# A change to a kernel

A Trainium2 kernel in raw Bass. Each change is traced through the code before it is run; then its result is given, and at the end why.

## The inputs

From the reference program:

~~~python
kernel_name = 'mk_gnn_ffn_d2_gnn_r8_885b67'
~~~

The reference program's inputs, by name, type and shape:

~~~text
x: float32 [6250, 256]
src: int32 [200000]
dst: int32 [200000]
L0_gnn_W: float32 [256, 256]
L0_gnn_b: float32 [256]
L0_ffn_W_fx: float32 [256, 512]
L0_ffn_b_fx: float32 [512]
L0_ffn_W_x: float32 [256, 512]
L0_ffn_b_x: float32 [512]
L0_ffn_W_slice: float32 [64, 64]
L0_ffn_b_slice: float32 [64]
L0_ffn_W_q: float32 [64, 64]
L0_ffn_W_k: float32 [64, 64]
L0_ffn_W_v: float32 [64, 64]
L0_ffn_W_out: float32 [512, 256]
L0_ffn_b_out: float32 [256]
L0_ffn_temperature: float32 [1, 8, 1, 1]
L1_gnn_Wl1: float32 [256, 256]
L1_gnn_Wr1: float32 [256, 256]
L1_gnn_b1: float32 [256]
L1_gnn_Wlin1: float32 [256, 256]
L1_gnn_blin1: float32 [256]
L1_gnn_Wl2: float32 [256, 256]
L1_gnn_Wr2: float32 [256, 256]
L1_gnn_b2: float32 [256]
L1_gnn_Wlin2: float32 [256, 256]
L1_gnn_blin2: float32 [256]
L1_ffn_gate_w: float32 [256, 8]
L1_ffn_gate_b: float32 [8]
L1_ffn_w1: float32 [8, 256, 1024]
L1_ffn_b1: float32 [8, 1024]
L1_ffn_w2: float32 [8, 1024, 256]
L1_ffn_b2: float32 [8, 256]
~~~

## The kernel

This version passes the check below. Parts that the changes do not touch are left out, as marked.

~~~python
import struct
from contextlib import ExitStack
import numpy as np
import concourse.bass as bass
from concourse import mybir
fp32 = mybir.dt.float32
fp32r = mybir.dt.float32r
bf16 = mybir.dt.bfloat16
i32 = mybir.dt.int32
ALU = mybir.AluOpType
ACT = mybir.ActivationFunctionType
AX = mybir.AxisListType
P = 128
N = 6250
D = 256
E = 200000
NB = -(-N // P)
LAST = N - (NB - 1) * P
KD = D // P
EPS = 1e-5
# ... lines 21 to 28 left out
BLKS = COLS // P
assert LANES * HELD == E and HELD % 64 == 0 and HELD <= COLS
TILES = NSLAB + NSLAB % 2
UNITS = TILES // 2
# ... lines 33 to 50 left out
class Own:
    def __init__(self, eng, sem):
        self.eng, self.sem, self.at, self.k = eng, sem, 0, 0
    def loop(self, at):
        self.at, self.k = at, 0
    def __call__(self, ins):
        self.k += 1
        ins.then_inc(self.sem, 1)
        self.eng.wait_ge(self.sem, self.at + self.k)
def ring(eng, n, body, ways=2, peel=1):
# ... lines 61 to 69 left out
def pairs(eng, n, body):
    ring(eng, n, body)
def moments(nc, step, stats, mv, var):
# ... lines 73 to 79 left out
    step(nc.vector.tensor_tensor(var[:, :], var[:, :], mv[:, 1, :], ALU.add))
    step(nc.vector.tensor_scalar(var[:, :], var[:, :], 1 / n2, None, ALU.mult))
class Core:
    def __init__(self, nc, ctx, ins, out):
        self.nc, self.ctx, self.ins, self.out = nc, ctx, ins, out
        self.sems = []
        self.ident = self.sb(ctx, "ident", [P, P], fp32)
        self.valid = self.sb(ctx, "valid", [P, NB], fp32)
        self.eps = self.sb(ctx, "eps", [P, 1], fp32)
        self.deg = self.sb(ctx, "deg", [P, 2, NB], fp32)
        self.dinv = self.sb(ctx, "dinv", [P, NB], fp32)
        self.stats = self.sb(ctx, "stats", [P, NB, 6], fp32)
# ... lines 92 to 94 left out
        self.x1, self.x2, self.rest, self.h1, self.x3 = map(scratch, ("x1", "x2", "rest", "h1", "x3"))
# ... lines 96 to 99 left out
    def sb(self, ctx, name, shape, dt):
        return ctx.enter_context(self.nc.sbuf_tensor(name, shape, dt))
    def ps(self, ctx, name, shape, dt=fp32):
        return ctx.enter_context(self.nc.psum_tensor(name, shape, dt))
    def sem(self, name):
        s = self.nc.alloc_semaphore(name)
        self.sems.append(s)
        return s
    def done(self):
        self.nc.clear_and_free_semaphores(self.sems)
        self.nc.all_engine_barrier()
        self.sems = []
def counts_slab(k, slab, b0, b1):
    v = k.counts[0:COUNTS, :].rearrange("(g p h w) o -> g p h (w o)", g=NSLAB, p=P, h=SH)
# ... lines 114 to 213 stand in the diff
        node = k.sb(c, "node", [LANES, 2, HELD], i32)
        low = k.sb(c, "low", [LANES, HELD], i32)
        bucket = k.sb(c, "bucket", [LANES, 2, HELD], i32)
        lane = k.sb(c, "lane", [P, 2], i32)
# ... lines 218 to 225 stand in the diff
        half = lambda v, q: v.rearrange("p (h q n) -> p h q n", h=2, q=2)[:, :, q, :]
        def sides(v, q, m):
            v = v[:, q * COLS // 2:(q + 1) * COLS // 2]
            d = 1 << (m - 1)
# ... lines 230 to 232 left out
            w = v.rearrange("p (x r a l) -> p x r a l", r=2, a=2, l=d)
            return [[w[:, :, r, i, :] for i in range(2)] for r in range(2)]
        with nc.Block() as block:
            @block.sync
# ... lines 237 to 248 stand in the diff
                tt, ts, stt = nc.vector.tensor_tensor, nc.vector.tensor_scalar, nc.vector.scalar_tensor_tensor
                def exchange(lo, hi, a, b):
                    tt(lo, a, b, ALU.min).then_inc(own, 1)
                    step.k += 1
# ... lines 253 to 261 left out
                step(ts(sign[:, :], lane[:, 0:1], -2.0, 1.0, ALU.mult, ALU.add))
                nc.vector.memset(key[:, 0, :], lost)
                nc.vector.memset(key[:, 1, :], lost)
# ... lines 265 to 268 left out
                step(ts(bucket[:, 0, :], bucket[:, 0, :], float(TILES), float(HIGH), ALU.mult, ALU.add))
                step(tt(bucket[:, 0, :], bucket[:, 0, :], bucket[:, 1, :], ALU.add))
                step(ts(bucket[:, 0, :], bucket[:, 0, :], 15, None, ALU.logical_shift_left))
                step(ts(low[:, :], src, P - 1, 8, ALU.bitwise_and, ALU.logical_shift_left))
                step(tt(bucket[:, 0, :], bucket[:, 0, :], low[:, :], ALU.bitwise_or))
                step(ts(low[:, :], dst, SW - 1, None, ALU.bitwise_and))
                step(tt(bucket[:, 0, :], bucket[:, 0, :], low[:, :], ALU.bitwise_or))
                step(ts(key[0:LANES, 0, 0:HELD], bucket[:, 0, :].bitcast(fp32), sign[0:LANES, 0:1], None, ALU.mult))
                at = 0
                size = 2
                while size <= COLS:
                    n = HELD if size <= 64 else HELD // 512 * 512 if size <= 512 else COLS
                    s = size // 2
                    while s:
                        a, b = apart(key[:, at, 0:n], s)
                        lo, hi = apart(key[:, 1 - at, 0:n], s)
                        if size == COLS and s == 1:
                            for cols in (slice(0, COLS // 2), slice(COLS // 2, COLS)):
                                exchange(*apart(key[:, 1 - at, cols], 1), *apart(key[:, at, cols], 1))
                                dve.sem_inc(lanes_sorted, 1)
                        else:
                            exchange(lo, hi, a, b[:, :, ::-1] if s == size // 2 and s > 1 else b)
                        at = 1 - at
                        s //= 2
                    size *= 2
                assert at == 0
                def first_across(m, q):
                    dve.wait_ge(side_ready, 4 * (m - 1) + q + 1)
                    old, new = sides(pT[:, :], q, m), sides(turned[:, 0, :], q, m)
                    kept = side[:, q, :].rearrange("p (r n) -> p r n", r=len(old))
                    for r in range(len(old)):
                        x = old[r][1 if r else 0]
                        y = kept[:, r, :].rearrange("p (x l) -> p x l", l=1 << (m - 1))
                        tt(new[r][0], x, y, ALU.min).then_inc(own, 1)
                        tt(new[r][1], x, y, ALU.max).then_inc(own, 1)
                        step.k += 2
                    dve.wait_ge(own, step.k)
                for m in range(1, 8):
                    for q in range(2):
                        first_across(m, q)
                    if m == 1:
                        dve.sem_inc(across_sorted, 2)
                    for i in range(1, m):
# ... lines 312 to 315 left out
                        else:
                            for q in range(2):
                                exchange(*apart_half(now, q, d), *apart_half(was, q, d))
                                dve.sem_inc(across_sorted, 1)
                    for q in range(2):
                        dve.wait_ge(side_ready, 4 * (m - 1) + q + 3)
                        old, new = half(pB[:, :], q), half(key[:, 0, :], q)
# ... lines 323 to 325 left out
                    while s > 1:
                        exchange(*apart(key[:, 1 - at, :], s), *apart(key[:, at, :], s))
                        at = 1 - at
                        s //= 2
                    assert at == 1
                    for cols in (slice(0, COLS // 2), slice(COLS // 2, COLS)):
                        exchange(*apart(key[:, 0, cols], 1), *apart(key[:, 1, cols], 1))
# ... lines 333 to 339 stand in the diff
                        old = sides(pT[:, :], q, m)
                        kept = side[:, q, :].rearrange("p (r n) -> p r n", r=len(old))
                        for r in range(len(old)):
                            last = nc.scalar.mul(kept[:, r, :].rearrange("p (x l) -> p x l", l=1 << (m - 1)),
                                                 old[r][0 if r else 1], -1.0)
                        last.then_inc(side_ready, 1)
                    for q in range(2):
                        act.wait_ge(back_in, 2 * (m - 1) + q + 1)
# ... lines 348 to 354 stand in the diff
                            last = nc.tensor.transpose(pT[:, b * P:(b + 1) * P], key[:, 0, b * P:(b + 1) * P], k.ident[:, :])
                        last.then_inc(across_in, 1)
                    for q in range(2):
                        pe.wait_ge(across_sorted, 2 * (m - 1) + q + 1)
                        for b in (b for b in range(BLKS) if b // (BLKS // 4) % 2 == q):
                            last = nc.tensor.transpose(pB[:, b * P:(b + 1) * P], turned[:, (m - 1) % 2, b * P:(b + 1) * P],
                                                       k.ident[:, :])
                        last.then_inc(back_in, 1)
def stage_steps(k, key):
    nc = k.nc
    PARTS = [(q, min(q + 8, NG)) for q in range(0, NG, 8)]
    with ExitStack() as c:
        ones = k.sb(c, "ones", [P, P], bf16)
# ... lines 368 to 370 left out
        base = k.sb(c, "base", [P, BLKS], fp32)
        top = k.sb(c, "top", [P, BLKS], i32)
        beta = k.sb(c, "beta", [P, BLKS], fp32)
        after = k.sb(c, "after", [P, BLKS], fp32)
# ... lines 375 to 386 left out
        with ExitStack() as c1:
            pC = k.ps(c1, "uC", [P, 6, 512])
            pE = k.ps(c1, "uE", [P, 2, 512])
            consts, pown, own, masks_made, masks_used, crow_made, col_made, idx_made, got_in = map(k.sem, (
                "u_consts", "u_pown", "u_own", "u_masks_made", "u_masks_used", "u_crow_made", "u_col_made",
                "u_idx_made", "u_got_in"))
            with nc.Block() as block:
                @block.gpsimd
                def _(pool):
# ... lines 396 to 403 left out
                    step(pool.affine_select(out=identb[:, :], in_=identb[:, :], compare_op=ALU.not_equal, fill=1.0,
                                            base=0, pattern=[[-1, P]], channel_multiplier=1))
# ... lines 406 to 413 left out
                def _(dve):
# ... lines 415 to 422 left out
                    for t in range(BLKS):
                        if t >= 2:
                            dve.wait_ge(masks_used, t - 1)
                        ts(mask[:, t % 2, :], irow[:, :], after[:, t:t + 1], None, ALU.is_ge).then_inc(masks_made, 1)
                        ts(omask[:, t % 2, :], orow[:, :], beta[:, t:t + 1], None, ALU.is_ge).then_inc(masks_made, 1)
# ... lines 428 to 434 left out
                    dve.sem_inc(idx_made, 1)
# ... lines 436 to 463 left out
        with ExitStack() as c1:
            pL = [k.ps(c1, f"uL{i}", [P, 2, 8, P], bf16) for i in range(len(PARTS))]
            own2, lows_made, lows_in = map(k.sem, ("u_own2", "u_lows_made", "u_lows_in"))
            with nc.Block() as block:
                @block.vector
                def _(dve):
                    step = Own(dve, own2)
                    tt, ts, stt = nc.vector.tensor_tensor, nc.vector.tensor_scalar, nc.vector.scalar_tensor_tensor
                    for lo, hi in PARTS:
# ... lines 473 to 482 left out
                        dve.sem_inc(lows_made, 1)
                @block.tensor
                def _(pe):
                    for i, (lo, hi) in enumerate(PARTS):
                        pe.wait_ge(lows_made, i + 1)
                        for j in range(2):
                            for g in range(lo, hi):
                                last = nc.tensor.transpose(pL[i][:, j, g - lo, :], lows[:, j, g * P:(g + 1) * P], identb[:, :])
                        last.then_inc(lows_in, 1)
                @block.scalar
                def _(act):
                    for i, (lo, hi) in enumerate(PARTS):
                        act.wait_ge(lows_in, i + 1)
                        n = (hi - lo) * P
                        for j in range(2):
                            nc.scalar.copy(k.twice[:, j, lo * P:hi * P, :], pL[i][:, j, 0:hi - lo, :].rearrange(
                                "p g n -> p (g n)").unsqueeze(2).to_broadcast([P, n, 2]))
def stage_tally(k, limit):
    nc = k.nc
    with ExitStack() as c:
# ... lines 503 to 508 left out
        junk = k.sb(c, "junk", [P, 2, UNITS], fp32)
# ... lines 510 to 512 left out
        (consts, cleared, hot_ready, stepped, taken, summed, own, deg_ready, top_ready, inbox_zeroed) = map(k.sem, (
            "v_consts", "v_cleared", "v_hot_ready", "v_stepped", "v_taken", "v_summed", "v_own", "v_deg_ready",
            "v_top_ready", "v_inbox_zeroed"))
        line_out = [k.sem(f"v_line_out{i}") for i in range(2)]
# ... lines 517 to 519 left out
        with nc.Block() as block:
            @block.sync
            def _(sp):
                def body(i, par, _):
                    sp.wait_ge(taken, UNITS * i + UNITS)
                    sp.dma_start(by_block[:, i, :, :], line[:, par, 0:NSLAB, :]).then_inc(line_out[par], 16)
                    if isinstance(i, int) and i == 1:
                        sp.wait_ge(consts, 1)
                        rows = k.inbox[0:EX * ROWS, :].rearrange("(p q r) d -> p q (r d)", p=P, q=8)
                        for q in range(8):
                            sp.dma_start(rows[:, q, :], blank[:, :]).then_inc(inbox_zeroed, 16)
# ... lines 531 to 535 left out
            def _(pool):
                pool.iota(ramp[:, :], [[1, SW + 2]], base=0, channel_multiplier=0, allow_small_or_imprecise_dtypes=True)
                pool.memset(blank[:, :], 0.0)
                pool.memset(nought[:, :], 0.0)
                pool.drain().then_inc(consts, 1)
                pool.wait_ge(deg_ready, 1)
                pool.partition_all_reduce(tops[:, 1:2], tops[:, 0:1], P, bass.bass_isa.ReduceOp.max).then_inc(top_ready, 1)
# ... lines 543 to 564 left out
            def _(act):
# ... lines 566 to 569 left out
                def line_of(i, par, t, first):
# ... lines 571 to 573 left out
                    for u in range(UNITS):
                        n = 2 if u < UNITS - 1 else 1
                        act.wait_ge(stepped, until[u])
                        nc.scalar.activation(line[:, par, 2 * u:2 * u + n, :].rearrange("p a n -> p (a n)"),
                                             acc[:, (first + u) % 8, 0:n * SW], ACT.Relu,
                                             accum_out=parts[:, par, u:u + 1]).then_inc(taken, 1)
# ... lines 580 to 582 left out
                    nc.scalar.activation(junk[:, par, :], parts[:, par, :], ACT.Relu,
                                         accum_out=k.deg[:, 0, bass.ds(i, 1)]).then_inc(summed, 1)
                def body(i, at, t):
                    line_of(i, at % 2, 4 * t + at // 2, at * UNITS)
# ... lines 587 to 604 left out
def stage_scale(k, h, m_parts):
    nc = k.nc
    deg1, root_ready, dinv_ready, hi_ready, own = map(k.sem, ("s_deg1", "s_root", "s_dinv", "s_hi", "s_own"))
# ... lines 608 to 621 left out
        def _(act):
            act.preload_act_table(ACT.Sqrt)
            act.wait_ge(deg1, 1)
            nc.scalar.activation(k.dinv[:, :], k.dinv[:, :], ACT.Sqrt).then_inc(root_ready, 1)
            act.wait_ge(dinv_ready, 1)
            for i in range(NB):
                nc.scalar.mul(m_parts[:, i, 0, :], h[:, i, :], k.dinv[:, i:i + 1]).then_inc(hi_ready, 1)
def stage_sum_out(k, m_parts, rows):
    nc = k.nc
    Q = 4
    groups = [list(range(q, min(q + Q, NB))) for q in range(0, NB, Q)]
# ... lines 633 to 643 left out
    with ExitStack() as c:
# ... lines 645 to 648 left out
        pT = [k.ps(c, f"cT{i}", [P, Q, P]) for i in range(Q + 1)]
# ... lines 650 to 653 left out
        t_done, act_out, dve_out, lo_out, mm_done, sum_used, new_ready, own = map(k.sem, (
# ... lines 655 to 661 left out
        with nc.Block() as block:
            @block.sync
            def _(sp):
                def body(i, par, _):
                    if not isinstance(i, int) or i >= 2:
                        sp.wait_ge(t_done, NQ * (i - 1))
                    sp.dma_start(rows[par][:, :, :], by_block[:, i, :, :]).then_inc(rows_in[par], 16)
                pairs(sp, NB, body)
# ... lines 670 to 678 left out
                def body(i, par, _):
                    pool.wait_ge(new_ready, i + 1)
                    pool.dma_start(k.x1[bass.ts(i, P), :], new[:, par, :]).then_inc(new_out[par], 16)
                    if not (isinstance(i, int) and i >= NB - 2):
                        load(i + 2, par)
# ... lines 684 to 733 left out
            def _(act):
                def body(i, par, _):
                    for q in range(0, NQ, 2):
                        act.wait_ge(t_done, number(i, q))
                        used(act, i, q)
                        nc.scalar.copy(turned[place(q)][:, 0:len(groups[q]), :],
                                       pT[place(q)][:, 0:len(groups[q]), :]).then_inc(act_out, 1)
                pairs(act, NB, body)
            @block.tensor
            def _(pe):
                many = pe.value_load(k.many[0:1, 0:1], min_val=0, max_val=1)
                def rows_body(large):
# ... lines 746 to 752 left out
                    def turn(i, par, q):
# ... lines 754 to 790 left out
def stage_slice(k):
    nc = k.nc
    PT = HG // P
    with ExitStack() as c:
        x = k.sb(c, "d_x", [P, NB, D], fp32)
        wT = k.sb(c, "d_wT", [P, NB, PT, P], fp32)
        mv = k.sb(c, "d_mv", [P, 2, NB], fp32)
        sd = k.sb(c, "d_sd", [P, NB], fp32)
        rstd = k.sb(c, "d_rstd", [P, NB], fp32)
# ... lines 800 to 805 left out
        sums = k.sb(c, "d_sums", [P, PT, D + 1], fp32)
        var_ready, sd_ready, own, w_in = map(k.sem, ("d_var", "d_sd", "d_own", "d_w_in"))
        NW = 8
        with ExitStack() as c1:
# ... lines 810 to 817 left out
            xnT = k.sb(c1, "d_xnT", [P, 2, KD, P], fp32)
# ... lines 819 to 826 left out
            pT = k.ps(c1, "dT", [P, KD, P])
# ... lines 828 to 833 left out
            x_in = [k.sem(f"d_x_in{i}") for i in range(2)]
            with nc.Block() as block:
# ... lines 836 to 857 left out
                def _(dve):
# ... lines 859 to 878 left out
                    def norm(i, w):
                        if not isinstance(i, int) or i >= 4:
                            dve.wait_ge(st_done, i - 3)
                        ts(xa[:, w, 0:D], x[:, i, :], mv[:, 0, bass.ts(i, 1)], rstd[:, bass.ts(i, 1)],
                           ALU.subtract, ALU.mult)
                        nc.vector.tensor_copy(xa[:, w, D:D + 1], k.valid[:, bass.ts(i, 1)]).then_inc(xn_ready, 1)
# ... lines 885 to 905 left out
                    def body(i, w, _):
                        step.loop(before + 3 * i)
                        if not (isinstance(i, int) and i >= NB - 1):
                            shift(i + 1, (w + 1) % 2)
                        total(i, w % 2)
                        if not (isinstance(i, int) and i >= NB - 3):
                            norm(i + 3, (w + 3) % 4)
# ... lines 913 to 917 left out
                def _(act):
# ... lines 919 to 921 left out
                    def turn(i, par):
                        act.wait_ge(t_done, i + 1)
                        if not isinstance(i, int) or i >= 2:
                            act.wait_ge(l_ready, i - 1)
                        nc.scalar.copy(xnT[:, par, :, :], pT[:, :, :]).then_inc(xnT_ready, 1)
# ... lines 927 to 938 left out
                    def body(i, par, _):
                        if not (isinstance(i, int) and i >= NB - 1):
                            exps(i + 1, 1 - par)
                        if not (isinstance(i, int) and i >= NB - 3):
                            turn(i + 3, 1 - par)
                        store(i)
                    pairs(act, NB, body)
                @block.gpsimd
                def _(pool):
                    def body(i, par, _):
                        pool.wait_ge(sums_done, i + 1)
                        if not isinstance(i, int) or i >= 2:
                            pool.wait_ge(w_done, i - 1)
                        nc.gpsimd.tensor_tensor(sw[:, par, :].rearrange("p (h g) -> p h g", h=H), ex[:, par, :, :],
                                                rs[:, par, :].unsqueeze(2).to_broadcast([P, H, G]), ALU.mult
                                                ).then_inc(sw_ready, 1)
                    pairs(pool, NB, body)
                @block.tensor
                def _(pe):
# ... lines 958 to 966 left out
                    def turn(i, w):
                        pe.wait_ge(xn_ready, i + 1)
                        if not isinstance(i, int) or i:
                            pe.wait_ge(xnT_ready, i)
                        for t in range(KD):
                            last = nc.tensor.transpose(pT[:, t, :], xa[:, w, t * P:(t + 1) * P], k.ident[:, :])
                        last.then_inc(t_done, 1)
# ... lines 974 to 1061 left out
                def _(act):
                    act.wait_ge(other_done, 5)
                    nc.scalar.activation(att[:, :, :], att[:, :, :], ACT.Exp, scale=float(C) ** -0.5).then_inc(other_done, 1)
# ... lines 1065 to 1112 left out
                def _(act):
                    def body(i, par, _):
                        if not isinstance(i, int) or i >= 2:
                            act.wait_ge(o_ready, i - 1)
                        nc.scalar.copy(st[:, par, :, :], wT[:, i, :, :]).then_inc(st_ready, 1)
                    pairs(act, NB, body)
# ... lines 1119 to 1143 left out
                def _(sp):
                    for q in range(7):
                        bs = slice(q * NB // 7, (q + 1) * NB // 7)
                        sp.wait_ge(x_done, bs.stop)
                        sp.dma_start(k.x2.rearrange("(b p) d -> p b d", p=P)[:, bs, :], x[:, bs, :]).then_inc(x_out, 16)
                    sp.wait_ge(x_out, 16 * 7)
def stage_project(k, n, source, u_parts, rest):
    nc = k.nc
    PB = 7
# ... lines 1153 to 1155 left out
    with ExitStack() as c:
# ... lines 1157 to 1163 left out
        mv = k.sb(c, f"p{n}_mv", [P, 2, NB], fp32)
        sd = k.sb(c, f"p{n}_sd", [P, NB], fp32)
        rstd = k.sb(c, f"p{n}_rstd", [P, NB], fp32)
        pT = [k.ps(c, f"p{n}T{i}", [P, KD, P]) for i in range(2)]
# ... lines 1168 to 1170 left out
        w_in, w_ready, var_ready, sd_ready, rstd_ready, row_ready, rest_ready, t_done, xT_ready, u_done, hi_ready, u_used, own = (
# ... lines 1172 to 1175 left out
        with nc.Block() as block:
# ... lines 1177 to 1262 left out
            def _(pe):
                def turn(i):
# ... lines 1265 to 1287 left out
def stage_mean_in(k, n, u_parts, rest, result):
# ... lines 1289 to 1291 left out
    with ExitStack() as c:
# ... lines 1293 to 1306 left out
        own, sum_used, mixed, seen_ready, seen_used = (
            k.sem(f"f{n}_{m}") for m in ("own", "sum_used", "mixed", "seen_ready", "seen_used"))
# ... lines 1309 to 1327 left out
            def _(pool):
                def body(g, par, t):
                    pool.wait_ge(mixed, g + 1)
                    pool.dma_start(slab_rows(result, g, width(g)), mix[:, par, 0:width(g), :]).then_inc(stored[par], 16)
                pairs(pool, NSLAB, body)
                pool.wait_ge(stored[0], 16 * ((NSLAB + 1) // 2))
                pool.wait_ge(stored[1], 16 * (NSLAB // 2))
# ... lines 1335 to 1444 left out
def stage_route(k, x3, tok, where, weight):
    nc = k.nc
    with ExitStack() as c:
        mv = k.sb(c, "g_mv", [P, 2, NB], fp32)
        sd = k.sb(c, "g_sd", [P, NB], fp32)
        rstd = k.sb(c, "g_rstd", [P, NB], fp32)
# ... lines 1451 to 1462 left out
        ones = k.sb(c, "g_ones", [P, P], fp32)
        pT = [k.ps(c, f"gT{i}", [P, KD, P]) for i in range(2)]
# ... lines 1465 to 1470 left out
        with nc.Block() as block:
            @block.sync
            def _(sp):
                sp.dma_start(x3[:, :, :], k.x3.rearrange("(b p) d -> p b d", p=P)).then_inc(x_in, 16)
                sp.dma_start(gw[:, :, :], k.ins["L1_ffn_gate_w"].rearrange("(t p) n -> p t n", p=P)).then_inc(w_in, 16)
                sp.dma_start(gb[:, :], row(k.ins["L1_ffn_gate_b"])).then_inc(w_in, 16)
            @block.gpsimd
            def _(pool):
# ... lines 1479 to 1483 left out
                step(pool.affine_select(out=upto[:, :], in_=upto[:, :], compare_op=ALU.is_ge, fill=0.0, base=0,
                                        pattern=[[1, P]], channel_multiplier=-1))
                pool.sem_inc(consts, 1)
                def body(i, par, _):
                    pool.wait_ge(tn_ready, i + 1)
                    pool.tensor_copy(tok[:, i, :], tn[:, par, :]).then_inc(stored, 1)
                pairs(pool, NB, body)
            @block.vector
            def _(dve):
# ... lines 1493 to 1500 left out
                def norm(i, par, _):
                    if not isinstance(i, int) or i >= 2:
                        dve.wait_ge(t_done, i - 1)
                        dve.wait_ge(stored, i - 1)
                    ts(tn[:, par, :], x3[:, i, :], mv[:, 0, bass.ts(i, 1)], rstd[:, bass.ts(i, 1)],
                       ALU.subtract, ALU.mult).then_inc(tn_ready, 1)
# ... lines 1507 to 1556 left out
                def body(i, par, _):
                    act.wait_ge(t_done, i + 1)
                    if not isinstance(i, int) or i >= 2:
                        act.wait_ge(g_done, i - 1)
                    nc.scalar.copy(tT[:, par, :, :], pT[par][:, :, :]).then_inc(tT_ready, 1)
# ... lines 1562 to 1565 left out
            def _(pe):
                pe.wait_ge(w_in, 32)
                def turn(i, par):
                    pe.wait_ge(tn_ready, i + 1)
                    if not isinstance(i, int) or i >= 2:
                        pe.wait_ge(tT_ready, i - 1)
                    for t in range(KD):
                        last = nc.tensor.transpose(pT[par][:, t, :], tn[:, par, t * P:(t + 1) * P], k.ident[:, :])
                    last.then_inc(t_done, 1)
# ... lines 1575 to 1593 left out
        def _(pool):
            for b in range(NB):
                n = P if b < NB - 1 else LAST
                pool.indirect_dma_start(out=k.inbox[:, :], out_offset=bass.IndirectOffsetOnAxis(ap=where[0:n, 0, b:b + 1], axis=0),
                                        in_=tok[0:n, b, :], in_offset=None).then_inc(sent, 16)
            pool.wait_ge(sent, 16 * NB)
def stage_experts(k, weight):
# ... lines 1601 to 1608 left out
    SLOTS = 4
    TERMS = ((0, 0), (0, 1), (1, 0))
    with ExitStack() as c:
# ... lines 1612 to 1626 left out
        pT = [k.ps(c, f"hT{i}", [P, KD, P]) for i in range(2)]
        pH = [k.ps(c, f"hH{i}", [P, 512]) for i in range(SLOTS)]
# ... lines 1629 to 1638 left out
        with nc.Block() as block:
# ... lines 1640 to 1663 left out
                def body(e, par, _):
                    if not (isinstance(e, int) and e == EX - 1):
                        split(e + 1, 1 - par)
                    pool.wait_ge(y_ready, TT * e + TT)
                    pool.dma_start(k.outbox.rearrange("(e t p) d -> p e t d", e=EX, p=P)[:, e, :, :], y[:, :, :]
                                   ).then_inc(y_out, 16)
# ... lines 1670 to 1675 left out
            def _(dve):
# ... lines 1677 to 1680 left out
                def split_rows(e, first=0):
                    for q in range(TT):
                        dve.wait_ge(t_done, TT * e + q + 1)
                        after(dve, h_done, NH * e)
                        nc.vector.tensor_copy(rT[:, 0, :, q, :], pT[q % 2][:, :, :]).then_inc(rhi_ready, 1)
# ... lines 1686 to 1691 left out
                def body(e, par, _):
                    for f in range(FT):
                        for j, (lo, hi) in enumerate(SPLIT):
                            n = 2 * f + j
                            dve.wait_ge(hi_ready, NH * e + n + 1)
                            tt(hT[:, 1, f, lo:hi], mid[:, n % SLOTS, 0:hi - lo], hT[:, 0, f, lo:hi].bitcast(fp32),
                               ALU.subtract).then_inc(h_ready, 1)
# ... lines 1699 to 1715 left out
                nc.vector.tensor_scalar(nils[:, 2:3], nils[:, 0:1], 0.0, None, ALU.not_equal).then_inc(nil_ready, 1)
# ... lines 1717 to 1719 left out
            def _(act):
                act.preload_act_table(ACT.Relu)
                def first_parts(e, par):
                    act.wait_ge(w_in, 32 * e + 32)
                    for raw, w in ((raw1, w1), (raw2, w2)):
                        nc.scalar.copy(w[par][:, 0, :, :], raw[:, :, :]).then_inc(whi_ready, 1)
                first_parts(0, 0)
                def body(e, par, t):
                    act.wait_ge(b1_in[par], 16 * t + 16)
                    after(act, y_done, TT * e)
                    def hidden(n):
                        f, (lo, hi) = n // 2, SPLIT[n % 2]
                        act.wait_ge(h_done, NH * e + n + 1)
                        after(act, h_ready, NH * e + n + 1 - SLOTS)
                        nc.scalar.activation(mid[:, n % SLOTS, 0:hi - lo], pH[n % SLOTS][:, 0:hi - lo], ACT.Relu,
                                             bias=b1[par][:, f:f + 1]).then_inc(mid_ready, 1)
                    hidden(0)
                    for n in range(NH):
# ... lines 1738 to 1741 left out
                        nc.scalar.copy(hT[:, 0, f, lo:hi], mid[:, n % SLOTS, 0:hi - lo]).then_inc(hi_ready, 1)
# ... lines 1743 to 1746 left out
            def _(pe):
                def turn(e):
                    pe.wait_ge(rows_in, 16 * e + 16)
                    for q in range(TT):
                        after(pe, rT_ready, TT * e + q - 1)
                        for t in range(KD):
                            last = nc.tensor.transpose(pT[q % 2][:, t, :], rows[:, q, t * P:(t + 1) * P], k.ident[:, :])
                        last.then_inc(t_done, 1)
                turn(0)
                def body(e, par, t_):
# ... lines 1757 to 1759 left out
                    for f in range(FT):
                        for j, (lo, hi) in enumerate(SPLIT):
# ... lines 1762 to 1769 left out
                            last.then_inc(h_done, 1)
# ... lines 1771 to 1783 left out
def stage_return(k, where, weight):
    nc = k.nc
    with ExitStack() as c:
        PB = 7
# ... lines 1788 to 1791 left out
        fetched = [k.sem(f"i_fetched{i}") for i in range(NB // PB)]
        padded, x_in, weighted, own, ready, stored = map(k.sem, ("i_padded", "i_x_in", "i_weighted", "i_own", "i_ready", "i_stored"))
        assert NB % PB == 0
        with nc.Block() as block:
            @block.gpsimd
            def _(pool):
                pool.memset(tok[:, NB - 1, :], 0.0).then_inc(padded, 1)
                for b in range(NB):
# ... lines 1800 to 1802 left out
                    pool.indirect_dma_start(out=tok[0:n, b, :], out_offset=None, in_=k.outbox[:, :],
                                            in_offset=bass.IndirectOffsetOnAxis(ap=where[0:n, 1, b:b + 1], axis=0)
                                            ).then_inc(fetched[b // PB], 16)
            @block.vector
            def _(dve):
# ... lines 1808 to 1810 left out
                dve.wait_ge(x_in, 16)
                odd_found = dve.value_load(k.odd[0:1, 0:1], min_val=0, max_val=1)
                with dve.If(odd_found < 1):
                    for q in range(NB // PB):
                        dve.wait_ge(weighted, PB * (q + 1))
                        bs = slice(q * PB, (q + 1) * PB)
                        tt(x3[:, bs, :], x3[:, bs, :], tok[:, bs, :], ALU.add).then_inc(ready, 1)
                with dve.If(odd_found > 0):
                    for q in range(NB // PB):
                        dve.wait_ge(weighted, PB * (q + 1))
                        bs = slice(q * PB, (q + 1) * PB)
                        y = tok[:, bs, :]
                        r, o = rest[:, q % 2, :, :], odd[:, q % 2, :, :]
                        step(ts(o, y, 0.0, 0.0, ALU.mult, ALU.not_equal))
                        step(ts(r, y, 10000.0, -10000.0, ALU.min, ALU.max))
                        step(nc.vector.copy_predicated(y, o, r))
                        step(tt(o, y, y, ALU.not_equal))
# ... lines 1828 to 1830 left out
            def _(act):
                for q in range(NB // PB):
                    act.wait_ge(fetched[q], 16 * PB)
                    for b in range(q * PB, (q + 1) * PB):
                        nc.scalar.mul(tok[:, b, :], tok[:, b, :], weight[:, b:b + 1]).then_inc(weighted, 1)
            @block.sync
            def _(sp):
                sp.dma_start(x3[:, :, :], k.x3.rearrange("(b p) d -> p b d", p=P)).then_inc(x_in, 16)
                whole = k.out[0:(NB - 1) * P, :].rearrange("(b p) d -> p b d", p=P)
                for q in range(NB // PB):
                    sp.wait_ge(ready, q + 1)
                    hi = min((q + 1) * PB, NB - 1)
                    sp.dma_start(whole[:, q * PB:hi, :], x3[:, q * PB:hi, :]).then_inc(stored, 16)
                sp.dma_start(k.out[(NB - 1) * P:N, :], x3[0:LAST, NB - 1, :]).then_inc(stored, 16)
                sp.wait_ge(stored, 16 * (NB // PB + 1))
def program(nc, ins, out, limit=EXACT):
    with ExitStack() as ctx:
        k = Core(nc, ctx, ins, out)
        with ExitStack() as c:
# ... lines 1850 to 1863 stand in the diff
            m_parts = k.sb(c, "m_parts", [P, NB, 2, D], fp32r)
            stage_scale(k, h, m_parts)
            stage_sum_out(k, m_parts, rows)
        k.done()
        stage_slice(k)
        with ExitStack() as c:
# ... lines 1870 to 1875 left out
        with ExitStack() as c:
            where = k.sb(c, "where", [P, 2, NB], i32)
            weight = k.sb(c, "weight", [P, NB], fp32)
            with ExitStack() as c1:
# ... lines 1880 to 1884 left out
def kernel(**inputs):
# ... lines 1886 to 1890 left out
    arrays["L0_gnn_Wt"] = arrays.pop("L0_gnn_W").T
# ... lines 1892 to 1896 left out
    ins = {n: nc.dram_tensor("in_" + n, a.shape, _mybir.dt.from_np(a.dtype), kind="ExternalInput").ap()
# ... lines 1898 to 1902 left out
~~~

## The check

Each version is built for the chip and then run in the instruction-level simulator with its race detector on. The run must end, and the outputs must be finite and agree with the reference within bounds. A version can fail by a data race, a semaphore race, a deadlock, NaN or inf, wrong values, a read of memory that it has not written, or a refusal by the build. The simulator fills memory that was never written with NaN and refuses most reads of bytes that still belong to an earlier tile.

## Change 1, to the kernel above

~~~diff
--- before.py
+++ after.py
@@ -114,100 +114,7 @@
     return v[slab, :, b0:b1, :]
 def row(vec, n=P):
     return vec.rearrange("(o n) -> o n", o=1).to_broadcast([n, vec.shape[0]])
-def stage_linear(k, x):
-    nc = k.nc
-    with ExitStack() as c:
-        wt = k.sb(c, "wt", [P, KD, D], fp32)
-        bias = k.sb(c, "bias", [P, D], fp32)
-        mv = k.sb(c, "mv", [P, 2, NB], fp32)
-        sd = k.sb(c, "sd", [P, NB], fp32)
-        rstd = k.sb(c, "rstd", [P, NB], fp32)
-        xn = k.sb(c, "xn", [P, 2, D], fp32)
-        xnT = k.sb(c, "xnT", [P, 2, KD, P], fp32)
-        pT = [k.ps(c, f"pT{i}", [P, KD, P]) for i in range(2)]
-        pH = [k.ps(c, f"pH{i}", [P, D]) for i in range(2)]
-        x_zeroed, stats_made, x_in, w_in, mask_made = map(
-            k.sem, ("a_x_zeroed", "a_stats_made", "a_x_in", "a_w_in", "a_mask_made"))
-        var_ready, sd_ready, xn_ready, t_done, xnT_ready, h_done, h_used, own, pown = map(
-            k.sem, ("a_var", "a_sd", "a_xn", "a_t", "a_xnT", "a_h", "a_h_used", "a_own", "a_pown"))
-        with nc.Block() as block:
-            @block.sync
-            def _(sp):
-                sp.wait_ge(x_zeroed, 1)
-                sp.dma_start(x[:, 0:NB - 1, :], k.ins["x"][0:(NB - 1) * P, :].rearrange(
-                    "(b p) d -> p b d", p=P)).then_inc(x_in, 16)
-                sp.dma_start(x[0:LAST, NB - 1, :], k.ins["x"][(NB - 1) * P:N, :]).then_inc(x_in, 16)
-                sp.dma_start(wt[:, :, :], k.ins["L0_gnn_Wt"].rearrange("(t p) n -> p t n", p=P)).then_inc(w_in, 16)
-                sp.dma_start(bias[:, :], row(k.ins["L0_gnn_b"])).then_inc(w_in, 16)
-            @block.gpsimd
-            def _(pool):
-                step = Own(pool, pown)
-                pool.memset(x[:, NB - 1, :], 0.0).then_inc(x_zeroed, 1)
-                pool.memset(k.eps[:, :], EPS)
-                step(pool.memset(k.ident[:, :], 0.0))
-                step(pool.affine_select(out=k.ident[:, :], in_=k.ident[:, :], compare_op=ALU.not_equal, fill=1.0,
-                                        base=0, pattern=[[-1, P]], channel_multiplier=1))
-                step(pool.memset(k.valid[:, :], 1.0))
-                pool.affine_select(out=k.valid[:, NB - 1:NB], in_=k.valid[:, NB - 1:NB], compare_op=ALU.is_ge,
-                                   fill=0.0, base=LAST - 1, pattern=[[0, 1]], channel_multiplier=-1
-                                   ).then_inc(mask_made, 1)
-            @block.vector
-            def _(dve):
-                step = Own(dve, own)
-                dve.wait_ge(x_in, 32)
-                with dve.Fori(0, NB) as i:
-                    nc.vector.bn_stats(k.stats[:, i, :], x[:, i, :]).then_inc(stats_made, 1)
-                dve.wait_ge(stats_made, NB)
-                moments(nc, step, k.stats, mv, sd)
-                dve.sem_inc(var_ready, 1)
-                dve.wait_ge(sd_ready, 1)
-                step(nc.vector.reciprocal(rstd[:, :], sd[:, :]))
-                def norm(i, par):
-                    dve.wait_ge(t_done, i)
-                    nc.vector.tensor_scalar(xn[:, par, :], x[:, i, :], mv[:, 0, bass.ts(i, 1)], rstd[:, bass.ts(i, 1)],
-                                            ALU.subtract, ALU.mult).then_inc(xn_ready, 1)
-                def add_bias(i, par):
-                    dve.wait_ge(h_done, i + 1)
-                    nc.vector.tensor_tensor(x[:, i, :], pH[par][:, :], bias[:, :], ALU.add).then_inc(h_used, 1)
-                dve.wait_ge(w_in, 32)
-                norm(0, 0)
-                def body(i, par, _):
-                    if not (isinstance(i, int) and i == NB - 1):
-                        norm(i + 1, 1 - par)
-                    add_bias(i, par)
-                pairs(dve, NB, body)
-            @block.scalar
-            def _(act):
-                act.wait_ge(var_ready, 1)
-                act.wait_ge(x_zeroed, 1)
-                act.wait_ge(mask_made, 1)
-                nc.scalar.activation(sd[:, :], sd[:, :], ACT.Sqrt, bias=k.eps[:, 0:1]).then_inc(sd_ready, 1)
-                def body(i, par, _):
-                    act.wait_ge(t_done, i + 1)
-                    act.wait_ge(h_used, i)
-                    nc.scalar.copy(xnT[:, par, :, :], pT[par][:, :, :]).then_inc(xnT_ready, 1)
-                pairs(act, NB, body)
-            @block.tensor
-            def _(pe):
-                pe.wait_ge(w_in, 32)
-                pe.wait_ge(mask_made, 1)
-                def turn(i, par):
-                    pe.wait_ge(xn_ready, i + 1)
-                    for t in range(KD):
-                        last = nc.tensor.transpose(pT[par][:, t, :], xn[:, par, t * P:(t + 1) * P], k.ident[:, :])
-                    last.then_inc(t_done, 1)
-                turn(0, 0)
-                def body(i, par, _):
-                    if not (isinstance(i, int) and i == NB - 1):
-                        turn(i + 1, 1 - par)
-                    pe.wait_ge(xnT_ready, i + 1)
-                    pe.wait_ge(h_used, i)
-                    for t in range(KD):
-                        last = nc.tensor.matmul(pH[par][:, :], xnT[:, par, t, :], wt[:, t, :],
-                                                start=(t == 0), stop=(t == KD - 1))
-                    last.then_inc(h_done, 1)
-                pairs(pe, NB, body)
-def stage_sort(k, key):
+def stage_sort(k, x, key):
     nc = k.nc
     lost = struct.unpack("f", struct.pack("I", (HIGH + NOWHERE) << 15))[0]
     with ExitStack() as c:
@@ -218,8 +125,28 @@
         sign = k.sb(c, "sign", [P, 1], fp32)
         turned = k.sb(c, "turned", [P, 2, COLS], fp32)
         side = k.sb(c, "side", [P, 2, COLS // 4], fp32)
+        wt = k.sb(c, "wt", [P, KD, D], fp32)
+        bias = k.sb(c, "bias", [1, D], fp32)
+        ones = k.sb(c, "ones1", [P, P], fp32)
+        sums = k.sb(c, "a_sums", [P, NB], fp32)
+        below = k.sb(c, "a_below", [P, NB], fp32)
+        squares = k.sb(c, "a_squares", [P, NB], fp32)
+        sd = k.sb(c, "a_sd", [P, NB], fp32)
+        rstd = k.sb(c, "a_rstd", [P, NB], fp32)
+        junk = k.sb(c, "a_junk", [P, 2, D], fp32)
+        xn = k.sb(c, "xn", [P, 3, D], fp32)
+        xnT = k.sb(c, "xnT", [P, 2, KD, P], fp32)
+        PB = 7
+        groups = NB // PB
         pT = k.ps(c, "sT", [P, COLS])
         pB = k.ps(c, "sB", [P, COLS])
+        pX = [pB[:, i * 512:i * 512 + D].rearrange("p (t n) -> p t n", t=KD) for i in range(2)]
+        pH = [pB[:, (i + 2) * 512:(i + 2) * 512 + D] for i in range(2)]
+        x_in = [k.sem(f"a_x_in{i}") for i in range(groups)]
+        (x_zeroed, w_in, mask_made, pown, sums_made, below_made, squares_made, sd_made, rstd_made, xn_ready, t_done,
+         xnT_ready, h_done, h_used) = map(k.sem, (
+             "a_x_zeroed", "a_w_in", "a_mask_made", "a_pown", "a_sums_made", "a_below_made", "a_squares_made", "a_sd_made",
+             "a_rstd_made", "a_xn", "a_t", "a_xnT", "a_h", "a_h_used"))
         edges_in, lane_made, own, lanes_sorted, across_in, across_sorted, back_in, side_ready, order_out = map(k.sem, (
             "t_edges_in", "t_lane_made", "t_own", "t_lanes_sorted", "t_across_in", "t_across_sorted", "t_back_in",
             "t_side_ready", "t_order_out"))
@@ -237,12 +164,43 @@
             def _(sp):
                 for j, name in enumerate(("src", "dst")):
                     sp.dma_start(node[:, j, :], k.ins[name].rearrange("(p n) -> p n", n=HELD)).then_inc(edges_in, 16)
+                sp.dma_start(wt[:, :, :], k.ins["L0_gnn_Wt"].rearrange("(t p) n -> p t n", p=P)).then_inc(w_in, 16)
+                sp.dma_start(bias[:, :], row(k.ins["L0_gnn_b"], 1)).then_inc(w_in, 16)
+                for q in range(groups - 1):
+                    sp.dma_start(x[:, q * PB:(q + 1) * PB, :], k.ins["x"][q * PB * P:(q + 1) * PB * P, :].rearrange(
+                        "(b p) d -> p b d", p=P)).then_inc(x_in[q], 16)
+                q = groups - 1
+                sp.dma_start(x[:, q * PB:NB - 1, :], k.ins["x"][q * PB * P:(NB - 1) * P, :].rearrange(
+                    "(b p) d -> p b d", p=P)).then_inc(x_in[q], 16)
+                sp.wait_ge(x_zeroed, 1)
+                sp.dma_start(x[0:LAST, NB - 1, :], k.ins["x"][(NB - 1) * P:N, :]).then_inc(x_in[q], 16)
                 sp.wait_ge(lanes_sorted, 2 * 8)
                 sp.dma_start(k.order.rearrange("(p t) n -> p (t n)", t=BLKS), key[:, 0, :]).then_inc(order_out, 16)
                 sp.wait_ge(order_out, 16)
             @block.gpsimd
             def _(pool):
+                step = Own(pool, pown)
                 pool.iota(lane[:, :], [[0, 2]], base=0, channel_multiplier=1).then_inc(lane_made, 1)
+                pool.memset(x[:, NB - 1, :], 0.0).then_inc(x_zeroed, 1)
+                pool.memset(k.eps[:, :], EPS)
+                pool.memset(ones[:, :], 1.0)
+                step(pool.memset(k.ident[:, :], 0.0))
+                step(pool.affine_select(out=k.ident[:, :], in_=k.ident[:, :], compare_op=ALU.not_equal, fill=1.0,
+                                        base=0, pattern=[[-1, P]], channel_multiplier=1))
+                step(pool.memset(k.valid[:, :], 1.0))
+                step(pool.affine_select(out=k.valid[:, NB - 1:NB], in_=k.valid[:, NB - 1:NB], compare_op=ALU.is_ge,
+                                        fill=0.0, base=LAST - 1, pattern=[[0, 1]], channel_multiplier=-1))
+                pool.sem_inc(mask_made, 1)
+                for q in range(groups):
+                    blocks = slice(q * PB, (q + 1) * PB)
+                    pool.wait_ge(sd_made, q + 1)
+                    pool.tensor_tensor(rstd[:, blocks], ones[:, 0:PB], sd[:, blocks], ALU.divide).then_inc(rstd_made, 1)
+                    pool.wait_ge(rstd_made, q + 1)
+                    for i in range(q * PB, (q + 1) * PB):
+                        if i >= 3:
+                            pool.wait_ge(t_done, i - 2)
+                        pool.tensor_scalar(xn[:, i % 3, :], x[:, i, :], below[:, i:i + 1], rstd[:, i:i + 1],
+                                           ALU.add, ALU.mult).then_inc(xn_ready, 1)
             @block.vector
             def _(dve):
                 step = Own(dve, own)
@@ -333,7 +291,40 @@
                         dve.sem_inc(lanes_sorted, 1)
             @block.scalar
             def _(act):
-                act.preload_act_table(ACT.Copy)
+                act.preload_act_table(ACT.Sqrt)
+                act.wait_ge(mask_made, 1)
+                def moments_of(q):
+                    blocks = slice(q * PB, (q + 1) * PB)
+                    act.wait_ge(x_in[q], 16 if q < groups - 1 else 32)
+                    for i in range(blocks.start, blocks.stop):
+                        nc.scalar.activation(junk[:, 0, :], x[:, i, :], ACT.Copy, accum_out=sums[:, i:i + 1]
+                                             ).then_inc(sums_made, 1)
+                    act.wait_ge(sums_made, blocks.stop)
+                    nc.scalar.mul(below[:, blocks], sums[:, blocks], -1.0 / D).then_inc(below_made, 1)
+                    act.wait_ge(below_made, q + 1)
+                    for i in range(blocks.start, blocks.stop):
+                        nc.scalar.activation(junk[:, 1, :], x[:, i, :], ACT.Square, bias=below[:, i:i + 1],
+                                             accum_out=squares[:, i:i + 1]).then_inc(squares_made, 1)
+                    act.wait_ge(squares_made, blocks.stop)
+                    nc.scalar.activation(sd[:, blocks], squares[:, blocks], ACT.Sqrt, bias=k.eps[:, 0:1], scale=1.0 / D
+                                         ).then_inc(sd_made, 1)
+                def turned_rows(i):
+                    act.wait_ge(t_done, i + 1)
+                    if i >= 2:
+                        act.wait_ge(h_done, i - 1)
+                    nc.scalar.copy(xnT[:, i % 2, :, :], pX[i % 2]).then_inc(xnT_ready, 1)
+                def linear_rows(i):
+                    act.wait_ge(h_done, i + 1)
+                    nc.scalar.copy(x[:, i, :], pH[i % 2]).then_inc(h_used, 1)
+                moments_of(0)
+                for q in range(groups):
+                    if q < groups - 1:
+                        moments_of(q + 1)
+                    for i in range(q * PB, (q + 1) * PB):
+                        turned_rows(i)
+                        if i:
+                            linear_rows(i - 1)
+                linear_rows(NB - 1)
                 for m in range(1, 8):
                     for q in range(2):
                         act.wait_ge(across_in, 2 * (m - 1) + q + 1)
@@ -348,7 +339,30 @@
                         nc.scalar.copy(side[:, q, :], half(pB[:, :], q)[:, 1, :]).then_inc(side_ready, 1)
             @block.tensor
             def _(pe):
+                pe.wait_ge(w_in, 32)
+                pe.wait_ge(mask_made, 1)
+                def turn(i):
+                    pe.wait_ge(xn_ready, i + 1)
+                    if i >= 2:
+                        pe.wait_ge(xnT_ready, i - 1)
+                    for t in range(KD):
+                        last = nc.tensor.transpose(pX[i % 2][:, t, :], xn[:, i % 3, t * P:(t + 1) * P], k.ident[:, :])
+                    last.then_inc(t_done, 1)
+                turn(0)
+                for i in range(NB):
+                    if i < NB - 1:
+                        turn(i + 1)
+                    pe.wait_ge(xnT_ready, i + 1)
+                    if i >= 2:
+                        pe.wait_ge(h_used, i - 1)
+                    nc.tensor.matmul(pH[i % 2], ones[0:1, :], bias[:, :], start=True, stop=False)
+                    for t in range(KD):
+                        last = nc.tensor.matmul(pH[i % 2], xnT[:, i % 2, t, :], wt[:, t, :], start=False,
+                                                stop=(t == KD - 1))
+                    last.then_inc(h_done, 1)
                 for m in range(1, 8):
+                    if m == 1:
+                        pe.wait_ge(h_used, NB)
                     for q in range(2):
                         pe.wait_ge(lanes_sorted, 2 * (m - 1) + q + 1)
                         for b in range(q * BLKS // 2, (q + 1) * BLKS // 2):
@@ -1850,14 +1864,13 @@
             assert 2 * NSLAB >= NB and SW == D
             h = k.sb(c, "rows", [P, 2 * NSLAB, D], fp32)
             rows = [h[:, i * NSLAB:(i + 1) * NSLAB, :] for i in range(2)]
-            stage_linear(k, h)
             with ExitStack() as c1:
                 k.slots = k.sb(c1, "slots", [1, BATCHES, BATCH + 2 + 2 * AHEAD + 2], i32)
                 k.ends = k.sb(c1, "ends", [1, NB, UNITS + 3], i32)
                 k.twice = k.sb(c1, "twice", [P, 2, SPAN, 2], bf16)
                 with ExitStack() as c2:
                     key = k.sb(c2, "key", [P, 2, COLS], fp32)
-                    stage_sort(k, key)
+                    stage_sort(k, h, key)
                     stage_steps(k, key)
                 k.done()
                 stage_tally(k, limit)
~~~

### Trace

1. Hunks in diff order.
   - `stage_linear` is removed: its block, tiles, PSUM `pT`/`pH`, and its 14 semaphores. `stage_sort` gains the argument `x`.
   - New SBUF tiles are `wt`, `bias [1,D]`, `ones1`, `sums`, `below`, `squares`, `sd`, `rstd`, `junk`, `xn` (3 slots) and `xnT` (2 slots). `pX` and `pH` are views of `pB`. There are 7 `x_in` semaphores and 14 others.
   - Sync gains the weight, bias and `x` loads.
   - Pool gains constants, `rstd` and `xn`.
   - Scalar gains moments, PSUM copies and the `x` write-back. Its table preload changes.
   - Tensor gains transposes and matmuls before the sort loop, plus a wait `h_used >= NB`.
   - The call site drops `stage_linear` and passes `h`.

2. Constants. NB = ceil(6250/128) = 49 and LAST = 6250 - 6144 = 106. PB = 7 gives 7 groups, and 7*7 = 49 covers every block. The view offsets are 0, 512, 1024 and 1536 fp32 elements, so each of the four views starts one 2 KiB bank and holds 256 fp32 (1 KiB). The highest end is 1792. COLS is left out, but `HELD // 512 * 512` with power-of-two merges and E = 200000 fits 2048. `pX` and `pH` then occupy four distinct banks of `pB`, and `pT` is separate.

3. Loads. Groups q = 0..5 fill blocks 7q..7q+6 and each raises its own `x_in[q]` to 16. Group 6 fills blocks 42..47, then rows 0..105 of block 48, giving 32 in total. Does the memset of block 48 race with its DMA? The memset increments `x_zeroed`, and sync waits for it before that DMA only; the other DMAs do not touch block 48. Scalar waits 32 for the last group, the full count of both DMAs, so no partial completion can satisfy it. Partitions 106..127 hold zeros. `w_in` is likewise waited at 32 for two DMAs.

4. Pool constants. `ones`, `k.eps`, `k.ident` and `k.valid` are written, then `step` waits for the affine selects, then `pool.sem_inc(mask_made, 1)` fires. A bare sequencer increment is not a completion signal, but the preceding `wait_ge` on `pown` holds the sequencer until the final affine_select completes. The eps and ones memsets carry no increment; are they finished? They precede instructions waited on four times, and each core takes its share in order (the Trainium skill, GPSIMD Engine Reference), so all eight cores finishing a later instruction implies the earlier memsets. Scalar and Tensor both wait `mask_made >= 1`.

5. Moments on Scalar. For q = 0, seven `Copy` activations write `sums[:, 0..6]`, then `act.wait_ge(sums_made, 7)`, then `below`, then wait 1, then seven `Square` with that bias, wait 7, then `Sqrt` to `sd`. For q = 3 the waits are 28, 4 and 28; for q = 6 they are 49, 7 and 49. Each same-engine read-after-write has its wait. `junk[:, 0, :]` is rewritten seven times and never read; Scalar's queue is strict FIFO and its results are discarded. `Copy` and `Square` are cheap table members beside `Sqrt`. The value is sqrt(sum((x-mean)^2)/256 + 1e-5); a padded row gives sqrt(1e-5), so its reciprocal is finite.

6. Pool group work. It waits `sd_made >= q+1` and divides `ones[:, 0:7]` by `sd`, both [P,7] in SBUF, with no PSUM operand. It then waits on its own `rstd_made`. `below` was finished before `sd`, because Scalar waited `below_made` on the way. The two pointer scalars are both fp32. The result is (x + below)*rstd, the intended normalisation.
   `xn` slot reuse: row 3 waits `t_done >= 1` (row 0 transposed), row 24 waits 22 (row 21), row 48 waits 46 (row 45). All match the distance of 3.

7. PSUM and `xnT` rotation.
   - `turn(2)` waits `xnT_ready >= 1`, so row 0 was copied out of `pX[0]`. `turn(25)` waits 24 (rows 0..23) and `turn(48)` waits 47 (rows 0..46).
   - `turned_rows(2)` waits `h_done >= 1` before overwriting `xnT[0]`; row 48 waits 47, so row 46's matmul is done.
   - Matmul row 2 waits `h_used >= 1`; row 48 waits 47, covering row 46.
   While Scalar reads bank `pX[i%2]`, Tensor writes the other `pX` or a `pH` bank whose last reader has been waited for. Is there a bank collision? None of the pairs leaves the same bank on both sides.

8. The bias matmul has stationary `ones[0:1,:]` (K = 1, M = 128), moving `bias [1,256]`, and `start=True`. The two following matmuls have `start=False`. No other group opens in that bank before the group ends, so the cleared bits affect only this group. The result is bias + xn·W, as before.

9. In-place write of `x[:, i, :]` from `linear_rows(i)`. The readers are Scalar's moments, completed at the `squares_made` wait, and Pool's tensor_scalar. The Pool read completes before `xn_ready`, then Tensor, then `t_done`, which Scalar waits at i+1 in `turned_rows`. The writer is therefore after both. Later group moments read only other blocks.

10. Is there a cycle among the engines? Tensor at i = 6 asks `turn(7)`, which needs `xn_ready >= 8` and `sd_made >= 2`. Scalar runs `moments_of(1)` before the rows of group 0, so that is supplied. At i = 13, `turn(14)` needs `sd_made >= 3`, and `moments_of(2)` precedes group 1. Scalar's `linear_rows(i-1)` needs `h_done >= i`, which needs `turn(i)`, `xnT_ready >= i` and `h_used >= i-2`; all are earlier. At the end, `linear_rows(48)` waits 49, which Tensor reaches without another `turn`. Past its group's `sd_made` and `rstd_made` waits, Pool's row i needs only row i-3's transpose. No cycle appears.

11. Hand-over to the sort. Tensor waits `h_used >= 49` before any sort transpose, so both PSUM views are drained before `pB` is reused for `back_in`. Scalar then begins its `across_in` loop. Vector reads `pB` only after `back_in`. Vector's waits on `side_ready` simply come later. The removed block's end barrier protected `k.ident` and `h`: the new `mask_made` covers ident here, and this block's end covers later stages.

12. Space. New tiles add 2048 + 1024 + 512 + 5*196 + 2048 + 3072 + 2048 = 11732 bytes. Printed tiles around them (`h` 50 KiB, `key` 16, `turned` 16, `side` 4, edge buffers about 31, `slots`, `ends` and `twice` together about 46) leave room below 208 KiB. Semaphores grow by 7. The name `ones1` avoids the later `ones`.

13. Weighing. No fault follows from the steps. The riskiest access is Scalar's in-place write of `x[:, i, :]` while Pool still normalises rows; the `act.wait_ge(t_done, i + 1)` line closes it, with `h_used >= NB` closing the borrowed PSUM. A remaining doubt is the builder's acceptance of the Pool divide and the `Copy` accumulator. The forecast is that the version passes.

Verdict before the run: it passes the check (chance of passing: 85 in 100).

### Result

The version was refused by the build.

~~~text
AssertionError: tensor_tensor on nc.gpsimd: divide with in0 dt.float32, in1 dt.float32 and out dt.float32 has no Pool-engine datapath: with a floating-point out the Pool engine runs only pow, or add, subtract and mult on floating-point inputs (neuron-cc: NCC_IBIR766 "the Pool engine only supports pow/add/subtract/mult for float TensorTensor", or NCC_IXCG966 / NCC_IXCG083 when in0 is a 32- or 64-bit integer); use nc.vector.tensor_tensor
  line 1913, in kernel: program(nc, ins, out)
  line 1873, in program: stage_sort(k, h, key)
  line 180, in stage_sort: @block.gpsimd
  line 197, in _: pool.tensor_tensor(rstd[:, blocks], ones[:, 0:PB], sd[:, blocks], ALU.divide).then_inc(rstd_made, 1)
~~~

## Trying a fix

The build refuses `pool.tensor_tensor(rstd[:, blocks], ones[:, 0:PB], sd[:, blocks], ALU.divide)`: in0, in1 and out are all float32, and for a floating-point out the message allows the Pool engine only pow, add, subtract and mult. Change 1 set this off by moving the reciprocal from `nc.vector.reciprocal` in `stage_linear` to Pool; step 13 left it as a doubt. A repair has to supply 1/sd in `rstd` before `rstd_made` rises. The message points to `nc.vector`, but Vector is the engine that sorts in this block, and a wait there on `sd_made` would tie the sort to Scalar's moments. Raising sd to the power -1 on Pool gives the same quotient where the change put it. It needs a tile of -1.0 as exponent. No other printed Pool instruction divides.

~~~diff
--- before.py
+++ after.py
@@ -117,4 +117,5 @@
 def stage_sort(k, x, key):
     nc = k.nc
+    PB_LINEAR = 7
     lost = struct.unpack("f", struct.pack("I", (HIGH + NOWHERE) << 15))[0]
     with ExitStack() as c:
@@ -129,4 +130,5 @@
         bias = k.sb(c, "bias", [1, D], fp32)
         ones = k.sb(c, "ones1", [P, P], fp32)
+        inverse = k.sb(c, "a_inverse", [P, PB_LINEAR], fp32)
         sums = k.sb(c, "a_sums", [P, NB], fp32)
         below = k.sb(c, "a_below", [P, NB], fp32)
@@ -185,4 +187,5 @@
                 pool.memset(k.eps[:, :], EPS)
                 pool.memset(ones[:, :], 1.0)
+                step(pool.memset(inverse[:, :], -1.0))
                 step(pool.memset(k.ident[:, :], 0.0))
                 step(pool.affine_select(out=k.ident[:, :], in_=k.ident[:, :], compare_op=ALU.not_equal, fill=1.0,
@@ -195,5 +198,5 @@
                     blocks = slice(q * PB, (q + 1) * PB)
                     pool.wait_ge(sd_made, q + 1)
-                    pool.tensor_tensor(rstd[:, blocks], ones[:, 0:PB], sd[:, blocks], ALU.divide).then_inc(rstd_made, 1)
+                    pool.tensor_tensor(rstd[:, blocks], sd[:, blocks], inverse[:, :], ALU.pow).then_inc(rstd_made, 1)
                     pool.wait_ge(rstd_made, q + 1)
                     for i in range(q * PB, (q + 1) * PB):
~~~

The operation becomes pow, which the message lists, with base `sd` and exponent -1.0, so `rstd` holds 1/sd. Every sd is at least about sqrt(1e-5), so the power is finite. The exponent's memset is waited for through `step`, and the tile costs 28 bytes per partition. Two risks remain: the name and operand order of `ALU.pow`, and a refusal or race in the Scalar and Tensor parts, which the build had not reached. Both look smaller than the chance of a pass. Chance of passing: 77 in 100.

The patched version failed with a data race.

~~~text
RaceCondition: Single-core race (core 0)
WRITE(a_junk) without proper synchronization with prior op WRITE(a_junk) which is Activation instruction #1, but this WRITE is only synchronized with Activation instructions through #0.
Prior Instruction I-916 : ACT Activation wait:S[a_x_in0]>=16 out=[dt.float32@a_junk_set:[[512, 128], [1, 256]], dt.float32@a_sums_set:[[49, 128], [1, 1]]] in=[dt.float32@rows_set:[[12800, 128], [1, 256]], 0, 1, 0] func=ActivationFunctionType.Copy  update:S[a_sums_made]++1
Current Instruction I-917 : ACT Activation out=[dt.float32@a_junk_set:[[512, 128], [1, 256]], dt.float32@a_sums_set+1:[[49, 128], [1, 1]]] in=[dt.float32@rows_set+256:[[12800, 128], [1, 256]], 0, 1, 0] func=ActivationFunctionType.Copy  update:S[a_sums_made]++1
~~~

### A second try, on top of the first

The first fault is gone: the build accepts the Pool pow, and another fault that the refusal hid now shows. I-916 and I-917 are the `Copy` activations of rows 0 and 1. Both write the same 256 elements of `a_junk` through `junk[:, 0, :]`, and I-917 carries no wait, so it is ordered only after Activation instruction #0, not #1. Step 5 counted on Scalar's FIFO and on `junk` never being read; the check asks for an order between the two writes all the same. `act.wait_ge(sums_made, blocks.stop)` comes only after all seven rows. The `Square` loop repeats the slip on `junk[:, 1, :]`, with `squares_made`. Each loop needs a wait, before row i, for the i increments of the rows before it.

~~~diff
--- before.py
+++ after.py
@@ -301,4 +301,6 @@
                     act.wait_ge(x_in[q], 16 if q < groups - 1 else 32)
                     for i in range(blocks.start, blocks.stop):
+                        if i:
+                            act.wait_ge(sums_made, i)
                         nc.scalar.activation(junk[:, 0, :], x[:, i, :], ACT.Copy, accum_out=sums[:, i:i + 1]
                                              ).then_inc(sums_made, 1)
@@ -307,4 +309,6 @@
                     act.wait_ge(below_made, q + 1)
                     for i in range(blocks.start, blocks.stop):
+                        if i:
+                            act.wait_ge(squares_made, i)
                         nc.scalar.activation(junk[:, 1, :], x[:, i, :], ACT.Square, bias=below[:, i:i + 1],
                                              accum_out=squares[:, i:i + 1]).then_inc(squares_made, 1)
~~~

Row i's write to `junk` now follows the completion of row i-1, within a group and across groups, in both loops. Each awaited count comes from an earlier activation of the same engine, so the waits cannot deadlock. The run stopped at the second row's activation, so the later rotations of `xn`, `xnT`, `pX` and `pH`, the bias matmul and the value of pow are still untested; their printed waits cover every reuse found, which makes a pass likely. Chance of passing: 80 in 100.

The patched version passed the check.

The pass confirms that the build takes the Pool pow, that the outputs stay within bounds, and that the race detector finds no race; the patched version was not run on a chip. The patch cures both faults for the check, with `rstd` still made on Pool. Nothing reads `junk`, and each activation's accumulator goes to its own column, so the new waits change no output value: they give the detector the order that it asks for. No run tested the `squares_made` wait alone. At the first row of each group after the first, the new waits repeat counts already awaited.

## Why change 1 failed

Two rules decide the case. The build's own message gives the first: with a floating-point output, divide is not among the operations that Pool runs. The assertion is raised while the `@block.gpsimd` body is traced, at q = 0. Before the change, `nc.vector.reciprocal(rstd[:, :], sd[:, :])` did this work.

The race detector gives the second: two Scalar activations that write the same bytes need a wait between them, even though they run on one engine and nobody reads the result. A wait on the earlier write's increment supplies it. This does not extend to every engine: the three matmuls into one `pH[i % 2]` have no wait between them and pass. Before the change `stage_linear` had no such scratch output: `bn_stats` wrote a separate slice of `k.stats` for each block, and one wait for `stats_made` at NB came before the first read.

On a chip. The build refuses this version, so no program exists and nothing reaches a chip.

The trace in hindsight. Step 6 went wrong. It quoted the divide and checked only shapes and memory: "both [P,7] in SBUF, with no PSUM operand". Whether Pool has a floating-point divide was assumed. Step 13 then named "the builder's acceptance of the Pool divide" as a doubt and forecast a pass without settling it. The printed code showed engine, ALU operation and three `fp32` tiles. It also showed a reciprocal moved from `nc.vector` to a Pool divide, which should have raised the question of operation support. The other doubt of step 13, the `Copy` accumulator, came to nothing: the patched version keeps it and passes.

Step 5 went wrong as well. It closed the repeated unwaited writes to `junk[:, 0, :]` with strict FIFO and discarded results, and the race detector refused exactly that. For the race detector, queue order alone does not show the earlier write complete when the next one starts. The step did not mention `junk[:, 1, :]`, which the `Square` activations rewrite in the same way.

The rotation counts of steps 6 and 7 and the 11732 bytes of step 12 recount correctly.

To carry over. When a change moves arithmetic to the Pool engine, check the ALU operation together with input and output dtypes against what Pool runs, as well as shapes and memory. A floating-point `tensor_tensor` with `divide` is refused there. Check discarded outputs too: scratch bytes that successive Scalar activations rewrite need a wait between the writes for the race detector, even if nothing reads them.
